# A change to a kernel

A Trainium2 kernel in raw Bass. Each change is traced through the code before it is run; then its result is given, and at the end why.

## The inputs

From the reference program:

~~~python
kernel_name = 'mk_decoder_postln_d1_seqx_r4_4ad5f7'
~~~

The reference program's inputs, by name, type and shape:

~~~text
x: float32 [16, 256, 256]
ctx_1024: float32 [16, 77, 256]
mask_BxSxS2_if1: int32 [16, 256, 77]
L0_attn_Wq: float32 [256, 1024]
L0_attn_Wk: float32 [256, 1024]
L0_attn_Wv: float32 [256, 1024]
L0_attn_Wo: float32 [1024, 256]
L0_attn_Wa: float32 [256, 16]
L0_attn_ba: float32 [16]
L0_xattn_Wq: float32 [256, 256]
L0_xattn_bq: float32 [256]
L0_xattn_Wk: float32 [256, 256]
L0_xattn_bk: float32 [256]
L0_xattn_Wv: float32 [256, 256]
L0_xattn_bv: float32 [256]
L0_xattn_Wo: float32 [256, 256]
L0_xattn_bo: float32 [256]
L0_ffn_router_w: float32 [8, 256]
L0_ffn_gate_w: float32 [8, 256, 512]
L0_ffn_gate_b: float32 [8, 512]
L0_ffn_up_w: float32 [8, 256, 512]
L0_ffn_up_b: float32 [8, 512]
L0_ffn_down_w: float32 [8, 512, 256]
L0_ffn_down_b: float32 [8, 256]
~~~

## The kernel

This version passes the check below. Parts that the changes do not touch are left out, as marked.

~~~python
from contextlib import ExitStack
import concourse.bass as bass
from concourse import mybir
F32 = mybir.dt.float32
F32R = mybir.dt.float32r
BF16 = mybir.dt.bfloat16
I32 = mybir.dt.int32
U32 = mybir.dt.uint32
ALU = mybir.AluOpType
ACT = mybir.ActivationFunctionType
AX = mybir.AxisListType
P = 128
LN_EPS = 1e-5
META = 4
# ... lines 15 to 24 left out
        self.E, _, self.FF = gate_w.shape
# ... lines 26 to 34 left out
        D, KC, NB, S2, E = sh.D, sh.KC, sh.NB, sh.S2, sh.E
# ... lines 36 to 39 left out
        def sb(name, shape, dt=F32):
            return ctx.enter_context(nc.sbuf_tensor(name, shape, dt))
# ... lines 42 to 55 left out
        self.KC, self.D, self.E, self.ROWS, self.CB = KC, D, E, ROWS, CB
# ... lines 57 to 85 left out
        first = 2 * (n - 5) * P
        rows = P + self.block_rows(2 * (n - 5) + 1)
# ... lines 88 to 100 left out
        for col, b_in in ((self.bq_col, bq), (self.bk_col, bk)):
            sp.dma_start(col[:], b_in.rearrange("(k p) -> p k", p=P), allow_slow_non_contiguous=True).then_inc(loaded, 16)
        for rows, b_in in ((self.bv_rows, bv), (self.bo_rows, bo)):
# ... lines 104 to 108 left out
def linear_attention(nc, sh, cross, x, wq, wk, wv, wo, wa, ba, x1_dram, x1_bo_dram):
    B, N, D, H, DH, NB, KC, PAIRS = sh.B, sh.N, sh.D, sh.H, sh.DH, sh.NB, sh.KC, sh.PAIRS
    PW = H * DH
    HALF = PW // 2
# ... lines 113 to 115 left out
    TRI = N + P
    DECAY_SHIFT, EPS, Z_FLOOR = 2.0, 1e-6, -80.0
    with ExitStack() as ctx:
        def sb(name, shape, dt=F32):
            return ctx.enter_context(nc.sbuf_tensor(name, shape, dt))
        def ps(name, shape, dt=F32):
            return ctx.enter_context(nc.psum_tensor(name, shape, dt))
        def sem(name):
            return sh.semaphore(nc, name)
# ... lines 125 to 132 left out
        ones, upto = sb("a_ones", [P, P]), sb("a_upto", [P, P])
# ... lines 134 to 146 left out
        probs, key_sum = sb("a_probs", [P, 2, TRI]), sb("a_key_sum", [P, 2, P])
# ... lines 148 to 164 left out
        ident_ready, consts_ready = sem("a_ident_ready"), sem("a_consts_ready")
        consts_step = sem("a_consts_step")
# ... lines 167 to 701 left out
def cross_attention(nc, sh, cross, x1_dram, x1_bo_dram, mask, x2_dram, sum_dram, logits_all):
    B, N, D, H, NB, KC, S2, E = sh.B, sh.N, sh.D, sh.H, sh.NB, sh.KC, sh.S2, sh.E
    DK = D // H
    ROWS = B * S2
    CB = -(-ROWS // P)
    SEQS = 4
    KCOLS = SEQS * S2
    PAD = 80
    HH = H // 2
    TILES = P // 32
# ... lines 712 to 719 left out
    with ExitStack() as ctx:
        def sb(name, shape, dt=F32):
            return ctx.enter_context(nc.sbuf_tensor(name, shape, dt))
        def ps(name, shape, dt=F32):
            return ctx.enter_context(nc.psum_tensor(name, shape, dt))
        def sem(name):
            return sh.semaphore(nc, name)
# ... lines 727 to 738 left out
        probs = [[sb(f"b_probs{n}_{blk}", [P, H, PAD]) for blk in range(NB)] for n in range(2)]
        top, den, rden = ([[sb(f"b_{x}{n}_{blk}", [P, H]) for blk in range(NB)] for n in range(2)]
                          for x in ("top", "den", "rden"))
# ... lines 742 to 746 left out
        minus_rstd, shift = sb("b_minus_rstd", [P, NB]), sb("b_shift", [P, NB])
        x2, x2T = sb("b_x2", [P, NB, D]), sb("b_x2T", [P, KC, N])
        spare = sb("b_spare", [P, D + META])
# ... lines 750 to 759 left out
        consts_ready, probs_cleared, v_cleared = sem("b_consts_ready"), sem("b_probs_cleared"), sem("b_v_cleared")
# ... lines 761 to 803 left out
        def _(sp):
# ... lines 805 to 819 left out
            def load_v(b, par):
# ... lines 821 to 824 left out
                for h, k0, k1, row, slot in value_pieces():
                    col = h % (HH // 2) * DK
# ... lines 827 to 866 left out
        def _(pool):
# ... lines 868 to 875 left out
            def shift(b, par, blk):
# ... lines 877 to 905 left out
        def _(act):
            def keep_k(n):
# ... lines 908 to 910 left out
                for side in range(HT):
                    ins = act.activation(k_all[:, t, c * SEQS:(c + 1) * SEQS, side, :], k_cols, ACT.Identity,
# ... lines 913 to 919 left out
            def keep_q(b):
# ... lines 921 to 923 left out
                for t in range(KC):
                    ins = act.activation(qT[:, t, :], ps_m[:, t, :], ACT.Identity, bias=bq_col[:, t:t + 1])
# ... lines 926 to 944 left out
            def normalise(b):
# ... lines 946 to 952 left out
                for blk in range(NB):
                    ins = act.activation(shift[:, blk:blk + 1], mv[:, blk, 0:1], ACT.Copy, scale=minus_rstd[:, blk:blk + 1])
# ... lines 955 to 959 left out
                for blk in range(NB):
                    ins = act.activation(x2[:, blk, :], resid[:, blk, :], ACT.Identity, bias=shift[:, blk:blk + 1],
                                         scale=rstd[:, blk:blk + 1])
# ... lines 963 to 1015 left out
        def _(vec):
            def k_bank(t):
                return k_banks[0] if t == 0 else ps_t[:, 0, :]
            def keep_first_k(t):
                vec.wait_ge(k_begun, t + 1)
                for side in range(HT):
                    ins = vec.tensor_scalar(k_now[0][:, t, side, :], k_bank(t)[:, 0:S2], bk_col[:, t:t + 1],
                                            pair_mask[:, side:side + 1], ALU.add, ALU.mult)
                ins.then_inc(k_first, 1)
            def keep_k_of_four():
                for t in range(KC):
                    k_cols = k_bank(t)[:, S2:KCOLS].rearrange("p (b s) -> p b s", s=S2)
                    for side in range(HT):
                        ins = vec.tensor_scalar(k_all[:, t, 1:SEQS, side, :], k_cols, bk_col[:, t:t + 1],
# ... lines 1030 to 1035 left out
            def keep_scores(b, par, blk):
# ... lines 1037 to 1043 left out
                for r in range(TILES):
                    ins = vec.scalar_tensor_tensor(
# ... lines 1046 to 1050 left out
                vec.tensor_reduce(top[par][blk][:], probs[par][blk][:, :, 0:S2], AX.X, ALU.max).then_inc(top_done, 1)
            def sums(b, par, blk):
                n = unit(b, blk)
                vec.wait_ge(exp_done, n + 1)
                vec.tensor_reduce(den[par][blk][:], probs[par][blk][:, :, 0:S2], AX.X, ALU.add).then_inc(den_done, 1)
                vec.wait_ge(den_done, n + 1)
                vec.reciprocal(rden[par][blk][:], den[par][blk][:]).then_inc(rden_done, 1)
            def add_residual(b):
# ... lines 1059 to 1062 left out
                vec.tensor_tensor(resid[:], ps_o[:], x_bo[:], ALU.add).then_inc(y_kept, 1)
            def statistics(b):
# ... lines 1065 to 1069 left out
                for blk in range(NB):
                    ins = vec.bn_aggr(mv[:, blk, :], stats[:, blk, :])
                ins.then_inc(var_ready, 1)
# ... lines 1073 to 1102 left out
        def _(pe):
# ... lines 1104 to 1166 left out
            def turn_probs(b, par, blk, groups):
# ... lines 1168 to 1171 left out
                flat = probs[par][blk][:].rearrange("p h k -> p (h k)")
# ... lines 1173 to 1261 left out
class Plan:
    def __init__(self, sh):
        self.T, self.HALF = 512, 256
        self.SHIFT = self.T.bit_length() - 1
        self.TOKENS = sh.B * sh.N
        self.BLOCKS = self.TOKENS // P
        self.BIGS = 2 * self.TOKENS // self.T
        self.HALVES = self.halves_needed(sh.E)
        self.TILES = self.BIGS + self.HALVES
        self.ROWS = self.BIGS * self.T + self.HALVES * self.HALF
        self.COLS = self.ROWS // P
# ... lines 1273 to 1275 left out
        for spare in range(self.BIGS + 1):
# ... lines 1277 to 1283 left out
    def blocks(self, t):
        return (self.T if not isinstance(t, int) or t < self.BIGS else self.HALF) // P
    def first_block(self, t):
        if not isinstance(t, int) or t <= self.BIGS:
            return t * (self.T // P)
        return (self.BIGS * self.T + (t - self.BIGS) * self.HALF) // P
    def blocks_of_parity(self, t, turn):
        if not isinstance(t, int) or t < self.BIGS:
            return self.T // P * (turn + 1)
        return (self.BIGS // 2 * self.T + (turn + 1 - self.BIGS // 2) * self.HALF) // P
def route_tokens(nc, sh, plan, logits, slot_col, slot_row, x2_dram, expert_of, tile_table):
    E, D = sh.E, sh.D
    NBK, T, HALF, BIGS, TILES = plan.BLOCKS, plan.T, plan.HALF, plan.BIGS, plan.TILES
    with ExitStack() as ctx:
        def sb(name, shape, dt=F32):
            return ctx.enter_context(nc.sbuf_tensor(name, shape, dt))
        def sem(name):
# ... lines 1301 to 1327 stand in the diff
        block = ctx.enter_context(nc.Block())
        @block.sync
        def _(sp):
            sp.wait_ge(meta_ready, 1)
            sp.dma_start(x2_dram[0:plan.TOKENS, D:D + META].rearrange("(n p) m -> p n m", p=P), meta[:]).then_inc(meta_stored, 16)
            sp.wait_ge(meta_stored, 16)
        @block.gpsimd
        def _(pool):
            pool.iota(order_i[:], pattern=[[-1, E]], base=E, channel_multiplier=0).then_inc(consts_step, 1)
# ... lines 1337 to 1356 stand in the diff
            def link(ins):
                steps[0] += 1
                ins.then_inc(step, 1)
                vec.wait_ge(step, steps[0])
            def over(cols):
# ... lines 1362 to 1465 stand in the diff
    blocks, first_block = plan.blocks, plan.first_block
    TB, FC = T // P, FF // P
    NBK, COLS = plan.BLOCKS, plan.COLS
    HOT = 8
    BATCHES = 2 * NBK // HOT
    with ExitStack() as ctx:
        def sb(name, shape, dt=F32):
            return ctx.enter_context(nc.sbuf_tensor(name, shape, dt))
        def ps(name, shape, dt=F32):
            return ctx.enter_context(nc.psum_tensor(name, shape, dt))
        def sem(name):
            return sh.semaphore(nc, name)
# ... lines 1478 to 1480 left out
        where = sb("e_where", [1, 2], I32)
        gu_raw = [sb(f"e_gu_raw{n}", [P, KC, 2 * FF]) for n in range(2)]
        dn_raw = [sb(f"e_dn_raw{n}", [P, FC, D]) for n in range(2)]
        gu_hi, gu_lo = ([sb(f"e_gu_{x}{n}", [P, KC, 2 * FF], F32R) for n in range(2)] for x in ("hi", "lo"))
# ... lines 1485 to 1488 left out
        share = [sb(f"e_share{n}", [P, TB]) for n in range(2)]
        target = [sb(f"e_target{n}", [P, TB], U32) for n in range(2)]
        spare_i, spare = sb("e_spare_i", [P, -(-COLS // TB), TB], I32), sb("e_spare", [P, -(-COLS // TB) * TB])
        used = sb("e_used", [P, COLS])
# ... lines 1493 to 1498 stand in the diff
        xT_hi, xT_lo = ([sb(f"e_xT_{x}{n}", [P, KC, T], F32R) for n in range(2)] for x in ("hi", "lo"))
        gate = [sb(f"e_gate{n}", [P, T]) for n in range(2)]
        hid = [sb(f"e_hid{f}", [P, T]) for f in range(FC)]
        hid_hi, hid_lo = sb("e_hid_hi", [P, FC, T], F32R), sb("e_hid_lo", [P, FC, T], F32R)
        y_out = [sb(f"e_y_out{n}", [P, TB, D]) for n in range(2)]
        ps_x = [ps(f"e_ps_x{k}", [P, T]) for k in range(KC)]
        ps_g, ps_u, ps_y = ([ps(f"e_ps_{x}{n}", [P, 512]) for n in range(2)] for x in "guy")
        rows_loaded, table_turned, table_ready = sem("e_rows_loaded"), sem("e_table_turned"), sem("e_table_ready")
        where_loaded, sp_turns, pool_turns = sem("e_where_loaded"), sem("e_sp_turns"), sem("e_pool_turns")
        vec_turns = sem("e_vec_turns")
# ... lines 1509 to 1514 stand in the diff
            sems("e_gu_hi_done"), sems("e_gu_lo_done"), sems("e_dn_hi_done"), sems("e_dn_lo_done"))
        x_turned, x_hi, x_lo = sem("e_x_turned"), sem("e_x_hi"), sem("e_x_lo")
        gu_made, gate_done, hid_done, hid_hi_done, hid_lo_done = (
            sems("e_gu_made"), sems("e_gate_done"), sems("e_hid_done"), sems("e_hid_hi_done"), sems("e_hid_lo_done"))
        y_made, y_kept, y_scaled = sems("e_y_made"), sems("e_y_kept"), sem("e_y_scaled")
        share_step, share_ready, target_ready = sem("e_share_step"), sem("e_share_ready"), sem("e_target_ready")
        block = ctx.enter_context(nc.Block())
        GU_LOADS, B_LOADS = 2, 2
        def all_tiles(eng, tile):
            for t in range(2):
                tile(t, t, 0)
            with eng.Fori(1, (BIGS - 2) // 2) as i:
                for par in range(2):
                    tile(2 * i + par, par, i)
            for t in range(BIGS - 2, TILES):
                tile(t, t % 2, t // 2)
        def has(t, ahead):
            return not isinstance(t, int) or 0 <= t + ahead < TILES
# ... lines 1533 to 1535 left out
        def _(sp):
# ... lines 1537 to 1539 left out
            def experts(t, first, count, loads):
                sp.dma_start(where[0:1, 0:count], tile_table[0:1, bass.ds(t + first, count)]).then_inc(where_loaded, 16)
# ... lines 1542 to 1551 left out
            def load_biases(e, t, par):
# ... lines 1553 to 1557 left out
                sp.dma_start(dn_bias[par][:], down_b[bass.ds(e, 1), :].to_broadcast([P, D])).then_inc(b_loaded[par], 16)
            def tile(t, par, turn):
                if has(t, 2):
                    e_next, e = experts(t, 1, 2, t + 2)
                    sp.wait_ge(gu_lo_done[par], turn + 1)
# ... lines 1563 to 1577 left out
            for par in range(2):
                sp.wait_ge(y_stored[par], 16 * plan.blocks_of_parity(TILES - 1 - (TILES - 1 - par) % 2, (TILES - 1 - par) // 2))
        @block.gpsimd
        def _(pool):
            pool.iota(count_i[:], pattern=[[1, P]], base=0, channel_multiplier=0).then_inc(counts_ready, 1)
            pool.iota(number_i[:], pattern=[[P, NBK]], base=1, channel_multiplier=1).then_inc(counts_ready, 1)
            pool.iota(spare_i[:], pattern=[[0, -(-COLS // TB)], [P, TB]], base=plan.TOKENS + 1, channel_multiplier=1).then_inc(counts_ready, 1)
# ... lines 1585 to 1591 left out
            def low_parts(par, turn):
                pool.wait_ge(gu_hi_done[par], turn + 1)
                pool.sem_inc(pool_turns, 1)
                for k in range(KC):
                    for cols in (slice(0, FF), slice(FF, 2 * FF)):
                        ins = pool.tensor_tensor(gu_lo[par][:, k, cols], gu_raw[par][:, k, cols],
                                                 gu_hi[par][:, k, cols].bitcast(F32), ALU.subtract)
                ins.then_inc(gu_lo_done[par], 1)
            def add_rows(t, par, turn):
                pool.wait_ge(y_scaled, first_block(t + 1))
                pool.wait_ge(target_ready, t + 1)
                if has(t, -1):
                    pool.wait_ge(y_stored[1 - par], 16 * plan.blocks_of_parity(t - 1, turn - 1 + par))
                pool.sem_inc(pool_turns, 1)
                for blk in range(blocks(t)):
                    pool.indirect_dma_start(sum_dram, bass.IndirectOffsetOnAxis(target[par][:, blk:blk + 1], 0),
                                            y_out[par][:, blk, :], None, compute_op=ALU.add).then_inc(y_stored[par], 16)
            def tile(t, par, turn):
                if has(t, 1):
                    low_parts(1 - par, turn + par)
                if has(t, -1):
# ... lines 1613 to 1619 stand in the diff
            add_rows(TILES - 1, (TILES - 1) % 2, (TILES - 1) // 2)
        @block.scalar
        def _(act):
            def gu_high(t, par, turn):
# ... lines 1624 to 1626 left out
                act.copy(gu_hi[par][:], gu_raw[par][:]).then_inc(gu_hi_done[par], 1)
            def dn_high(t, par, turn):
# ... lines 1629 to 1631 left out
                act.copy(dn_hi[par][:], dn_raw[par][:]).then_inc(dn_hi_done[par], 1)
            def x_high(t, par):
                act.wait_ge(x_turned, t + 1)
                rows = blocks(t) * P
                for k in range(KC):
                    ins = act.copy(xT_hi[par][:, k, 0:rows], ps_x[k][:, 0:rows])
                ins.then_inc(x_hi, 1)
            def tile(t, par, turn):
                rows = blocks(t) * P
                def gates(f):
# ... lines 1642 to 1645 left out
                def hid_high(f):
# ... lines 1647 to 1649 left out
                    act.copy(hid_hi[:, f, 0:rows], hid[f][:, 0:rows]).then_inc(hid_hi_done[n], 1)
                def scale_y(blk):
                    act.wait_ge(y_kept[blk % 2], rounds(t - 1) + blk // 2 + 1)
                    act.activation(y_out[1 - par][:, blk, :], y_out[1 - par][:, blk, :], ACT.Copy,
                                   scale=share[1 - par][:, blk:blk + 1]).then_inc(y_scaled, 1)
# ... lines 1655 to 1657 left out
                gates(0)
                gates(1)
# ... lines 1660 to 1669 left out
                gates(2)
                if has(t, 1):
                    dn_high(t + 1, 1 - par, turn + par)
                hid_high(2)
# ... lines 1674 to 1681 stand in the diff
            all_tiles(act, tile)
            last = TILES - 1
            act.wait_ge(share_ready, TILES)
            for blk in range(blocks(last)):
                act.wait_ge(y_kept[blk % 2], rounds(last) + blk // 2 + 1)
                act.activation(y_out[last % 2][:, blk, :], y_out[last % 2][:, blk, :], ACT.Copy,
                               scale=share[last % 2][:, blk:blk + 1]).then_inc(y_scaled, 1)
        @block.vector
        def _(vec):
            def x_low(t, par):
                vec.wait_ge(x_hi, t + 1)
                rows = blocks(t) * P
                for k in range(KC):
                    ins = vec.tensor_tensor(xT_lo[par][:, k, 0:rows], ps_x[k][:, 0:rows], xT_hi[par][:, k, 0:rows].bitcast(F32),
                                            ALU.subtract)
                ins.then_inc(x_lo, 1)
            def keep_y(t, par, turn):
                if has(t, -2):
                    vec.wait_ge(y_stored[par], 16 * plan.blocks_of_parity(t - 2, turn - 1))
                vec.tensor_copy(target[par][:, 0:blocks(t)], token[:, bass.ds(first_block(t), blocks(t))]).then_inc(target_ready, 1)
                for blk in range(blocks(t)):
                    n = blk % 2
                    vec.wait_ge(y_made[n], rounds(t) + blk // 2 + 1)
                    vec.tensor_tensor(y_out[par][:, blk, :], ps_y[n][:, 0:D], dn_bias[par][:], ALU.add).then_inc(y_kept[n], 1)
            def dn_low(par, turn):
                vec.wait_ge(dn_hi_done[par], turn + 1)
                vec.sem_inc(vec_turns, 1)
                vec.tensor_tensor(dn_lo[par][:], dn_raw[par][:], dn_hi[par][:].bitcast(F32), ALU.subtract)\
                    .then_inc(dn_lo_done[par], 1)
            def shares(t, par):
# ... lines 1712 to 1714 left out
                vec.scalar_tensor_tensor(share[par][:, 0:nb], x_in[par][:, 0:nb, D + 2], expert_of[:, bass.ds(t, 1)],
                                         x_in[par][:, 0:nb, D], ALU.is_equal, ALU.mult).then_inc(share_step, 1)
                vec.wait_ge(share_step, t + 1)
                vec.tensor_tensor(share[par][:, 0:nb], share[par][:, 0:nb], x_in[par][:, 0:nb, D + 1], ALU.add).then_inc(share_ready, 1)
# ... lines 1719 to 1723 left out
            def tile(t, par, turn):
                rows = blocks(t) * P
                def hidden(f):
# ... lines 1727 to 1730 left out
                    vec.scalar_tensor_tensor(hid[f][:, 0:rows], ps_u[n][:, 0:rows], bias[par][:, 1, f:f + 1], gate[n][:, 0:rows],
                                             ALU.add, ALU.mult).then_inc(hid_done[n], 1)
                def hid_low(f):
                    n, m = f % 2, t * (FC // 2) + f // 2
                    vec.wait_ge(hid_hi_done[n], m + 1)
                    vec.tensor_tensor(hid_lo[:, f, 0:rows], hid[f][:, 0:rows], hid_hi[:, f, 0:rows].bitcast(F32), ALU.subtract)\
# ... lines 1737 to 1746 left out
                for f in range(2, FC):
                    hidden(f)
                    hid_low(2 * f - 4)
# ... lines 1750 to 1771 stand in the diff
            vec.scalar_tensor_tensor(token[:], ps_u[0][:, 0:COLS], -1.0, used[:], ALU.add, ALU.add).then_inc(token_kept, 1)
# ... lines 1773 to 1781 stand in the diff
        def _(pe):
            pe.wait_ge(rows_loaded, 32)
            pe.transpose(ps_y[0][:, 0:2 * E * FC], bias_rows[:], ident[0:2 * E * FC, 0:2 * E * FC]).then_inc(table_turned, 1)
            pe.wait_ge(table_ready, 1)
            def turn_x(t, par, turn):
                pe.wait_ge(x_loaded[par], 16 * plan.blocks_of_parity(t, turn))
# ... lines 1788 to 1792 left out
            def gate_up(t, par, f):
# ... lines 1794 to 1796 left out
                for out, first in ((ps_g[n], 0), (ps_u[n], FF)):
                    cols = slice(first + f * P, first + (f + 1) * P)
# ... lines 1799 to 1802 left out
            def down(t, par, turn):
# ... lines 1804 to 1806 left out
                for blk in range(blocks(t)):
                    n, rows = blk % 2, slice(blk * P, (blk + 1) * P)
                    pe.wait_ge(y_kept[n], rounds(t) + blk // 2)
                    todo = [p for f in range(FC) for p in ((hid_hi, dn_hi, f), (hid_hi, dn_lo, f), (hid_lo, dn_hi, f))]
                    for s, (h, w, f) in enumerate(todo):
                        mm = pe.matmul(ps_y[n][:, 0:D], h[:, f, rows], w[par][:, f, :], start=(s == 0), stop=(s == len(todo) - 1))
                    mm.then_inc(y_made[n], 1)
            def tile(t, par, turn):
                pe.wait_ge(x_lo, t + 1)
                pe.wait_ge(gu_lo_done[par], turn + 1)
# ... lines 1817 to 1819 left out
                    down(t - 1, 1 - par, turn - 1 + par)
                if has(t, 1):
                    turn_x(t + 1, 1 - par, turn + par)
# ... lines 1823 to 1828 stand in the diff
                                   start=(i == 0 and j == 0), stop=(i == BATCHES - 1 and j == HOT - 1))
                mm.then_inc(hot_used, 1)
            turn_x(0, 0, 0)
            all_tiles(pe, tile)
            down(TILES - 1, (TILES - 1) % 2, (TILES - 1) // 2)
def combine(nc, sh, plan, sum_dram, out):
    D, NBK = sh.D, plan.BLOCKS
    G = 4
    GROUPS = NBK // G
    ON_ACT = (0, 1)
    ON_VEC, ON_POOL = 2, 3
    with ExitStack() as ctx:
        def sb(name, shape, dt=F32):
            return ctx.enter_context(nc.sbuf_tensor(name, shape, dt))
        def sem(name):
            return sh.semaphore(nc, name)
        rows = [sb(f"f_rows{i}", [P, G, D]) for i in range(GROUPS)]
        stats, mv = sb("f_stats", [P, NBK, 6]), sb("f_mv", [P, NBK, 2])
        ln_var, rstd, shift = sb("f_ln_var", [P, NBK]), sb("f_rstd", [P, NBK]), sb("f_shift", [P, NBK])
# ... lines 1848 to 1869 left out
        def _(vec):
            def statistics(i):
# ... lines 1872 to 1876 left out
                for j in range(G):
                    ins = vec.bn_aggr(mv[:, i * G + j, :], stats[:, i * G + j, :])
                ins.then_inc(var_ready, 1)
            def normalise(i):
# ... lines 1881 to 1884 left out
                vec.tensor_scalar(rows[i][:, ON_VEC, :], rows[i][:, ON_VEC, :], mv[:, n, 0:1], rstd[:, n:n + 1],
                                  ALU.subtract, ALU.mult).then_inc(vec_done, 1)
# ... lines 1887 to 1892 left out
        def _(act):
            act.preload_act_table_set("natural_log_exp_and_others")
            act.wait_ge(eps_ready, 1)
            def root(i):
# ... lines 1897 to 1899 left out
                act.activation(rstd[:, cols(i)], ln_var[:, cols(i)], ACT.Exp, scale=-0.5).then_inc(rstd_ready, 1)
            def normalise(i):
                act.wait_ge(shift_ready, i + 1)
                for j in ON_ACT:
                    n = i * G + j
                    ins = act.activation(rows[i][:, j, :], rows[i][:, j, :], ACT.Identity, bias=shift[:, n:n + 1], scale=rstd[:, n:n + 1])
                ins.then_inc(act_done, 1)
# ... lines 1907 to 1912 left out
        def _(pool):
            pool.memset(eps_col[:], LN_EPS).then_inc(eps_ready, 1)
            for i in range(GROUPS):
# ... lines 1916 to 1918 left out
                pool.tensor_scalar(rows[i][:, ON_POOL, :], rows[i][:, ON_POOL, :], mv[:, n, 0:1], rstd[:, n:n + 1],
                                   ALU.subtract, ALU.mult).then_inc(pool_done, 1)
def decoder_layer(nc, x, ctx_1024, mask, Wq, Wk, Wv, Wo, Wa, ba, xWq, xbq, xWk, xbk, xWv, xbv, xWo, xbo,
                  router_w, gate_w, gate_b, up_w, up_b, down_w, down_b, out):
    with ExitStack() as ctx:
        sh = Shapes(x, Wq, ctx_1024, gate_w)
        plan = Plan(sh)
        x1_dram = nc.dram_tensor("x1_rows", list(x.shape), F32).ap()
        x1_bo_dram = nc.dram_tensor("x1_bo_rows", list(x.shape), F32).ap()
        x2_dram = nc.dram_tensor("x2_rows", [plan.TOKENS + plan.T, sh.D + META], F32).ap()
# ... lines 1929 to 1935 stand in the diff
        linear_attention(nc, sh, cross, x, Wq, Wk, Wv, Wo, Wa, ba, x1_dram, x1_bo_dram)
        sh.end_stage(nc)
        logits_all = sb("logits_all", [P, plan.BLOCKS, sh.E])
        cross_attention(nc, sh, cross, x1_dram, x1_bo_dram, mask, x2_dram, sum_dram, logits_all)
        sh.end_stage(nc)
        route_tokens(nc, sh, plan, logits_all, slot_col, slot_row, x2_dram, expert_of, tile_table)
        run_experts(nc, sh, plan, cross.ident, x2_dram, slot_col, slot_row, expert_of, tile_table,
                    gate_w, gate_b, up_w, up_b, down_w, down_b, sum_dram)
        combine(nc, sh, plan, sum_dram, out)
# ... lines 1945 to 1960 left out
~~~

## The check

Each version is built for the chip and then run in the instruction-level simulator with its race detector on. The run must end, and the outputs must be finite and agree with the reference within bounds. A version can fail by a data race, a semaphore race, a deadlock, NaN or inf, wrong values, a read of memory that it has not written, or a refusal by the build. The simulator fills memory that was never written with NaN and refuses most reads of bytes that still belong to an earlier tile.

## Change 1, to the kernel above

~~~diff
--- before.py
+++ after.py
@@ -1301,27 +1301,29 @@
             return sh.semaphore(nc, name)
         shifted, probs, rest = sb("r_shifted", [P, NBK, E]), sb("r_probs", [P, NBK, E]), sb("r_rest", [P, NBK, E])
         same, key = sb("r_same", [P, NBK, E]), sb("r_key", [P, NBK, E])
-        picked = [sb(f"r_picked{k}", [P, NBK, E]) for k in range(2)]
-        both = sb("r_both", [P, NBK, E])
+        picked = sb("r_picked", [P, 2, NBK, E])
+        both = sb("r_both", [P, NBK, E], BF16)
         top, tot = [sb(f"r_top{k}", [P, NBK]) for k in range(2)], sb("r_tot", [P, NBK])
         col, rcol = sb("r_col", [P, NBK]), sb("r_rcol", [P, NBK])
         order = sb("r_order", [P, E])
         order_i = sb("r_order_i", [P, E], I32)
-        in_big = sb("r_in_big", [P, NBK, E])
+        in_big, key_both = sb("r_in_big", [P, NBK, E]), sb("r_key_both", [P, 2, NBK, E])
         tile_no, tile_no_i = sb("r_tile_no", [P, TILES]), sb("r_tile_no_i", [P, TILES], I32)
-        before, ones = sb("r_before", [P, P]), sb("r_ones", [P, P])
-        sums = [sb(f"r_sums{k}", [P, NBK, E]) for k in range(2)]
-        in_block, rank = sb("r_in_block", [P, NBK, E]), sb("r_rank", [P, NBK, E])
-        slot_f, slot_i = sb("r_slot_f", [P, NBK]), sb("r_slot_i", [P, NBK], I32)
+        reached = sb("r_reached", [P, TILES, E - 1])
+        before, ones = sb("r_before", [P, P], BF16), sb("r_ones", [P, P], BF16)
+        within, within_two, always = sb("r_within", [P, E, NBK]), sb("r_within_two", [P, 2, E]), sb("r_always", [P, 2 * E])
+        running, rank = sb("r_running", [P, E, NBK]), sb("r_rank", [P, E, NBK])
+        slot_f, slot_i = sb("r_slot_f", [P, 2, NBK]), sb("r_slot_i", [P, 2, NBK], I32)
         full_i, extra, some = sb("r_full_i", [P, E], I32), sb("r_extra", [P, E]), sb("r_some", [P, E])
-        kinds = [sb(f"r_kinds{k}", [P, 3, E]) for k in range(2)]
-        base, fits, used = sb("r_base", [P, 2]), sb("r_fits", [P, 2, E]), sb("r_used", [P, 2, E])
-        ends = [sb(f"r_ends{k}", [P, 2, E]) for k in range(2)]
+        bigs, rests, left = sb("r_bigs", [P, 3, E]), sb("r_rests", [P, 2, E]), sb("r_left", [P, 2, E])
+        full_sum, rest_sums = sb("r_full_sum", [P, 1]), sb("r_rest_sums", [P, 2, E])
+        used, ends = sb("r_used", [P, 2, E]), sb("r_ends", [P, 2, E])
         firsts, limit, shift = sb("r_firsts", [P, 2, E]), sb("r_limit", [P, E]), sb("r_shift", [P, E])
         gates = [sb(f"r_gates{k}", [P, NBK]) for k in range(2)]
         meta = sb("r_meta", [P, NBK, META])
-        ps_rank = ctx.enter_context(nc.psum_tensor("r_ps_rank", [P, 2, NBK * E], F32))
+        ps_rank = ctx.enter_context(nc.psum_tensor("r_ps_rank", [P, 2, 512], F32))[:, :, 0:E * NBK]
         consts_step, consts_ready, step = sem("r_consts_step"), sem("r_consts_ready"), sem("r_step")
+        floats_ready = sem("r_floats_ready")
         shifted_done, exp_done, picks_ready, ranked = (
             sem("r_shifted_done"), sem("r_exp_done"), sem("r_picks_ready"), sem("r_ranked"))
         meta_ready, meta_stored = sem("r_meta_ready"), sem("r_meta_stored")
@@ -1337,20 +1339,28 @@
             pool.iota(tile_no_i[:, 0:BIGS], pattern=[[1, BIGS]], base=0, channel_multiplier=0).then_inc(consts_step, 1)
             pool.iota(tile_no_i[:, BIGS:TILES], pattern=[[1, TILES - BIGS]], base=0, channel_multiplier=0).then_inc(consts_step, 1)
             pool.memset(ones[:], 1.0).then_inc(consts_step, 1)
-            pool.wait_ge(consts_step, 4)
+            pool.memset(within[:], 1.0).then_inc(consts_step, 1)
+            pool.memset(within_two[:], 1.0).then_inc(consts_step, 1)
+            pool.memset(always[:], 1.0).then_inc(consts_step, 1)
+            pool.wait_ge(consts_step, 7)
+            pool.memset(within[:, :, 0:1], 0.0).then_inc(consts_ready, 1)
+            pool.memset(within_two[:, :, 0:1], 0.0).then_inc(consts_ready, 1)
             pool.affine_select(out=before[:], in_=ones[:], compare_op=ALU.is_gt, fill=0.0, base=0,
                                pattern=[[1, P]], channel_multiplier=-1).then_inc(consts_ready, 1)
         @block.scalar
         def _(act):
+            act.wait_ge(consts_step, 3)
+            act.copy(order[:], order_i[:]).then_inc(floats_ready, 1)
+            act.copy(tile_no[:], tile_no_i[:]).then_inc(floats_ready, 1)
             act.wait_ge(shifted_done, 1)
             act.activation(probs[:], shifted[:], ACT.Exp).then_inc(exp_done, 1)
         @block.tensor
         def _(pe):
             pe.wait_ge(picks_ready, 1)
-            pe.wait_ge(consts_ready, 1)
-            flat = both[:].rearrange("p n e -> p (n e)")
-            pe.matmul(ps_rank[:, 0, :], before[:], flat, start=True, stop=True)
-            pe.matmul(ps_rank[:, 1, :], ones[:], flat, start=True, stop=True).then_inc(ranked, 1)
+            pe.wait_ge(consts_ready, 3)
+            by_expert = both[:].rearrange("p n e -> p e n")
+            pe.matmul(ps_rank[:, 1, :], ones[:], by_expert, start=True, stop=True).then_inc(ranked, 1)
+            pe.matmul(ps_rank[:, 0, :], before[:], by_expert, start=True, stop=True).then_inc(ranked, 1)
         @block.vector
         def _(vec):
             steps = [0]
@@ -1362,104 +1372,79 @@
                 return cols.unsqueeze(2).to_broadcast([P, NBK, E])
             def each_block(row):
                 return row.unsqueeze(1).to_broadcast([P, NBK, E])
-            vec.wait_ge(consts_ready, 1)
-            link(vec.tensor_copy(order[:], order_i[:]))
-            link(vec.tensor_copy(tile_no[:], tile_no_i[:]))
             link(vec.tensor_reduce(col[:], logits[:], AX.X, ALU.max))
             vec.tensor_tensor(shifted[:], logits[:], over(col[:]), ALU.subtract).then_inc(shifted_done, 1)
             vec.wait_ge(exp_done, 1)
             link(vec.tensor_reduce(col[:], probs[:], AX.X, ALU.add))
             link(vec.reciprocal(rcol[:], col[:]))
             link(vec.tensor_tensor(probs[:], probs[:], over(rcol[:]), ALU.mult))
-            for k, left in ((0, probs), (1, rest)):
-                link(vec.tensor_reduce(top[k][:], left[:], AX.X, ALU.max))
-                link(vec.tensor_tensor(same[:], left[:], over(top[k][:]), ALU.is_equal))
+            vec.wait_ge(floats_ready, 2)
+            for k, pool_of in ((0, probs), (1, rest)):
+                link(vec.tensor_reduce(top[k][:], pool_of[:], AX.X, ALU.max))
+                link(vec.tensor_tensor(same[:], pool_of[:], over(top[k][:]), ALU.is_equal))
                 link(vec.tensor_tensor(key[:], same[:], each_block(order[:]), ALU.mult))
                 link(vec.tensor_reduce(col[:], key[:], AX.X, ALU.max))
-                link(vec.tensor_tensor(picked[k][:], key[:], over(col[:]), ALU.is_equal))
+                link(vec.tensor_tensor(picked[:, k, :, :], key[:], over(col[:]), ALU.is_equal))
                 if k == 0:
-                    link(vec.tensor_scalar(meta[:, :, 2], col[:], -1.0, float(E), ALU.mult, ALU.add))
-                    link(vec.scalar_tensor_tensor(rest[:], picked[0][:], -2.0, probs[:], ALU.mult, ALU.add))
-            link(vec.tensor_tensor(both[:], picked[0][:], picked[1][:], ALU.add))
-            vec.tensor_tensor(tot[:], top[0][:], top[1][:], ALU.add).then_inc(picks_ready, 1)
-            vec.wait_ge(picks_ready, 1)
+                    vec.tensor_scalar(meta[:, :, 2], col[:], -1.0, float(E), ALU.mult, ALU.add)
+                    link(vec.scalar_tensor_tensor(rest[:], picked[:, 0, :, :], -2.0, probs[:], ALU.mult, ALU.add))
+            vec.tensor_tensor(both[:], picked[:, 0, :, :], picked[:, 1, :, :], ALU.add).then_inc(picks_ready, 1)
+            link(vec.tensor_tensor(tot[:], top[0][:], top[1][:], ALU.add))
             link(vec.tensor_scalar(tot[:], tot[:], 1e-9, None, ALU.add))
             link(vec.reciprocal(rcol[:], tot[:]))
+            vec.wait_ge(consts_ready, 3)
+            vec.wait_ge(ranked, 1)
+            totals_of_blocks = ps_rank[:, 1, :]
+            link(vec.tensor_tensor_scan(running[:].rearrange("p e n -> p (e n)"), within[:].rearrange("p e n -> p (e n)"),
+                                        totals_of_blocks, 0.0, ALU.mult, ALU.add))
+            rows = running[:, :, NBK - 1]
+            vec.wait_ge(ranked, 2)
+            link(vec.tensor_tensor(rank[:].rearrange("p e n -> p (e n)"), running[:].rearrange("p e n -> p (e n)"), totals_of_blocks, ALU.subtract))
+            link(vec.tensor_tensor(rank[:].rearrange("p e n -> p (e n)"), rank[:].rearrange("p e n -> p (e n)"), ps_rank[:, 0, :], ALU.add))
+            full, long, short = bigs[:, 0, :], rests[:, 0, :], rests[:, 1, :]
+            link(vec.tensor_copy(full_i[:], rows))
+            link(vec.tensor_scalar(full_i[:], full_i[:], plan.SHIFT, None, ALU.logical_shift_right))
+            link(vec.tensor_copy(full, full_i[:]))
+            link(vec.scalar_tensor_tensor(extra[:], full, -float(T), rows, ALU.mult, ALU.add))
+            vec.tensor_reduce(full_sum[:], full, AX.X, ALU.add)
+            vec.tensor_scalar(some[:], extra[:], 0.0, None, ALU.is_gt)
+            link(vec.tensor_scalar(long, extra[:], float(HALF), None, ALU.is_gt))
+            link(vec.tensor_tensor(short, some[:], long, ALU.subtract))
+            link(vec.tensor_tensor_scan(rest_sums[:].rearrange("p k e -> p (k e)"), always[:], rests[:].rearrange("p k e -> p (k e)"),
+                                        full_sum[:, 0:1], ALU.mult, ALU.add))
+            link(vec.scalar_tensor_tensor(bigs[:, 1:3, :], rest_sums[:], float(BIGS), rests[:], ALU.is_le, ALU.mult))
+            vec.tensor_reduce(used[:, 0, :], bigs[:].rearrange("p k e -> p e k"), AX.X, ALU.add)
+            link(vec.tensor_tensor(left[:], rests[:], bigs[:, 1:3, :], ALU.subtract))
+            link(vec.scalar_tensor_tensor(used[:, 1, :], left[:, 0, :], 2.0, left[:, 1, :], ALU.mult, ALU.add))
+            link(vec.tensor_tensor_scan(ends[:].rearrange("p k e -> p (k e)"), within_two[:].rearrange("p k e -> p (k e)"),
+                                        used[:].rearrange("p k e -> p (k e)"), 0.0, ALU.mult, ALU.add))
+            link(vec.tensor_tensor(firsts[:], ends[:], used[:], ALU.subtract))
+            vec.tensor_scalar(limit[:], used[:, 0, :], float(T), None, ALU.mult)
+            link(vec.tensor_scalar(shift[:], firsts[:, 1, :], float(HALF), float(BIGS * T), ALU.mult, ALU.add))
+            link(vec.tensor_tensor(shift[:], shift[:], limit[:], ALU.subtract))
+            link(vec.scalar_tensor_tensor(firsts[:, 0, :], firsts[:, 0, :], float(T), shift[:], ALU.mult, ALU.subtract))
+            by_block = rank[:].rearrange("p e n -> p n e")
+            link(vec.tensor_tensor(in_big[:], by_block, each_block(limit[:]), ALU.is_lt))
+            vec.tensor_tensor(key[:], by_block, each_block(shift[:]), ALU.add)
+            link(vec.tensor_tensor(in_big[:], in_big[:], each_block(firsts[:, 0, :]), ALU.mult))
+            link(vec.tensor_tensor(key[:], key[:], in_big[:], ALU.add))
+            link(vec.tensor_tensor(key_both[:], picked[:], key[:].unsqueeze(1).to_broadcast([P, 2, NBK, E]), ALU.mult))
+            link(vec.tensor_reduce(slot_f[:], key_both[:], AX.X, ALU.add))
+            link(vec.tensor_copy(slot_i[:], slot_f[:]))
+            link(vec.tensor_scalar(slot_i[:], slot_i[:], P.bit_length() - 1, None, ALU.logical_shift_right))
+            link(vec.tensor_copy(slot_col[:], slot_i[:]))
+            link(vec.scalar_tensor_tensor(slot_row[:], slot_col[:], -float(P), slot_f[:], ALU.mult, ALU.add))
+            for n, tiles in enumerate((slice(0, BIGS), slice(BIGS, TILES))):
+                wide = [P, tiles.stop - tiles.start, E - 1]
+                vec.tensor_tensor(reached[:, tiles, :], tile_no[:, tiles].unsqueeze(2).to_broadcast(wide),
+                                  ends[:, n, 0:E - 1].unsqueeze(1).to_broadcast(wide), ALU.is_ge)
+            link(vec.tensor_reduce(expert_of[:], reached[:], AX.X, ALU.add))
+            link(vec.tensor_copy(tile_table[:], expert_of[0:1, :]))
             for k in range(2):
                 link(vec.tensor_tensor(gates[k][:], top[k][:], rcol[:], ALU.mult))
             link(vec.tensor_tensor(meta[:, :, 0], gates[0][:], gates[1][:], ALU.subtract))
             link(vec.tensor_copy(meta[:, :, 3], gates[0][:]))
             vec.tensor_copy(meta[:, :, 1], gates[1][:]).then_inc(meta_ready, 1)
-            vec.wait_ge(ranked, 1)
-            link(vec.tensor_copy(in_block[:], ps_rank[:, 0, :].rearrange("p (n e) -> p n e", e=E)))
-            link(vec.tensor_copy(sums[0][:], ps_rank[:, 1, :].rearrange("p (n e) -> p n e", e=E)))
-            a, b = sums
-            d = 1
-            while d < NBK:
-                link(vec.tensor_copy(b[:, 0:d, :], a[:, 0:d, :]))
-                link(vec.tensor_tensor(b[:, d:NBK, :], a[:, d:NBK, :], a[:, 0:NBK - d, :], ALU.add))
-                a, b = b, a
-                d *= 2
-            link(vec.tensor_tensor(rank[:], a[:], ps_rank[:, 1, :].rearrange("p (n e) -> p n e", e=E), ALU.subtract))
-            link(vec.tensor_tensor(rank[:], rank[:], in_block[:], ALU.add))
-            def running_sums(pair, count):
-                have, other = pair
-                d = 1
-                while d < E:
-                    link(vec.tensor_copy(other[:, 0:count, 0:d], have[:, 0:count, 0:d]))
-                    link(vec.tensor_tensor(other[:, 0:count, d:E], have[:, 0:count, d:E], have[:, 0:count, 0:E - d], ALU.add))
-                    have, other = other, have
-                    d *= 2
-                return have
-            rows = a[:, NBK - 1, :]
-            full, long, short = (kinds[0][:, n, :] for n in range(3))
-            link(vec.tensor_copy(full_i[:], rows))
-            link(vec.tensor_scalar(full_i[:], full_i[:], plan.SHIFT, None, ALU.logical_shift_right))
-            link(vec.tensor_copy(full, full_i[:]))
-            link(vec.scalar_tensor_tensor(extra[:], full, -float(T), rows, ALU.mult, ALU.add))
-            link(vec.tensor_scalar(some[:], extra[:], 0.0, None, ALU.is_gt))
-            link(vec.tensor_scalar(long, extra[:], float(HALF), None, ALU.is_gt))
-            link(vec.tensor_tensor(short, some[:], long, ALU.subtract))
-            link(vec.tensor_copy(used[:, 0, :], full))
-            link(vec.tensor_copy(used[:, 1, :], short))
-            link(vec.scalar_tensor_tensor(used[:, 1, :], long, 2.0, used[:, 1, :], ALU.mult, ALU.add))
-            totals = running_sums(kinds, 3)
-            kept = used[:, 0, :]
-            link(vec.tensor_copy(base[:, 0:1], totals[:, 0, E - 1:E]))
-            link(vec.tensor_tensor(base[:, 1:2], totals[:, 0, E - 1:E], totals[:, 1, E - 1:E], ALU.add))
-            for n in range(2):
-                link(vec.tensor_scalar(fits[:, n, :], totals[:, n + 1, :], base[:, n:n + 1], float(BIGS), ALU.add, ALU.is_le))
-            link(vec.tensor_scalar(limit[:], extra[:], float(HALF), None, ALU.is_gt))
-            link(vec.tensor_tensor(some[:], some[:], limit[:], ALU.subtract))
-            link(vec.tensor_tensor(fits[:, 0, :], fits[:, 0, :], limit[:], ALU.mult))
-            link(vec.tensor_tensor(fits[:, 1, :], fits[:, 1, :], some[:], ALU.mult))
-            for n in range(2):
-                link(vec.tensor_tensor(kept, kept, fits[:, n, :], ALU.add))
-                link(vec.scalar_tensor_tensor(used[:, 1, :], fits[:, n, :], float(n - 2), used[:, 1, :], ALU.mult, ALU.add))
-            link(vec.tensor_copy(ends[0][:], used[:]))
-            a = running_sums(ends, 2)
-            link(vec.tensor_tensor(firsts[:], a[:], used[:], ALU.subtract))
-            link(vec.tensor_scalar(limit[:], used[:, 0, :], float(T), None, ALU.mult))
-            link(vec.tensor_scalar(shift[:], firsts[:, 1, :], float(HALF), float(BIGS * T), ALU.mult, ALU.add))
-            link(vec.tensor_tensor(shift[:], shift[:], limit[:], ALU.subtract))
-            link(vec.scalar_tensor_tensor(firsts[:, 0, :], firsts[:, 0, :], float(T), shift[:], ALU.mult, ALU.subtract))
-            link(vec.tensor_tensor(in_big[:], rank[:], each_block(limit[:]), ALU.is_lt))
-            link(vec.tensor_tensor(in_big[:], in_big[:], each_block(firsts[:, 0, :]), ALU.mult))
-            link(vec.tensor_tensor(rank[:], rank[:], each_block(shift[:]), ALU.add))
-            link(vec.tensor_tensor(rank[:], rank[:], in_big[:], ALU.add))
-            for k in range(2):
-                link(vec.tensor_tensor(key[:], picked[k][:], rank[:], ALU.mult))
-                link(vec.tensor_reduce(slot_f[:], key[:], AX.X, ALU.add))
-                link(vec.tensor_copy(slot_i[:], slot_f[:]))
-                link(vec.tensor_scalar(slot_i[:], slot_i[:], P.bit_length() - 1, None, ALU.logical_shift_right))
-                link(vec.tensor_copy(slot_col[k][:], slot_i[:]))
-                link(vec.scalar_tensor_tensor(slot_row[k][:], slot_col[k][:], -float(P), slot_f[:], ALU.mult, ALU.add))
-            for n, tiles in enumerate((slice(0, BIGS), slice(BIGS, TILES))):
-                link(vec.tensor_scalar(expert_of[:, tiles], tile_no[:, tiles], a[:, n, 0:1], None, ALU.is_ge))
-                for e in range(1, E - 1):
-                    link(vec.scalar_tensor_tensor(expert_of[:, tiles], tile_no[:, tiles], a[:, n, e:e + 1],
-                                                  expert_of[:, tiles], ALU.is_ge, ALU.add))
-            link(vec.tensor_copy(tile_table[:], expert_of[0:1, :]))
 def run_experts(nc, sh, plan, ident, x2_dram, slot_col, slot_row, expert_of, tile_table, gate_w, gate_b, up_w, up_b, down_w, down_b, sum_dram):
     E, D, FF, KC = sh.E, sh.D, sh.FF, sh.KC
     T, BIGS, TILES = plan.T, plan.BIGS, plan.TILES
@@ -1493,6 +1478,7 @@
         count_i, count = sb("e_count_i", [P, P], I32), sb("e_count", [P, P])
         number_i, number = sb("e_number_i", [P, NBK], I32), sb("e_number", [P, NBK])
         row_hot = [sb(f"e_row_hot{n}", [P, HOT, P], F32R) for n in range(2)]
+        col_is = [sb(f"e_col_is{n}", [P, HOT, COLS]) for n in range(2)]
         col_hot = [sb(f"e_col_hot{n}", [P, HOT, COLS], F32R) for n in range(2)]
         token = sb("e_token", [P, COLS])
         index = [sb(f"e_index{n}", [P, TB], U32) for n in range(2)]
@@ -1509,6 +1495,7 @@
         gu_loaded, dn_loaded, b_loaded = sems("e_gu_loaded"), sems("e_dn_loaded"), sems("e_b_loaded")
         x_loaded, y_stored = sems("e_x_loaded"), sems("e_y_stored")
         counts_ready, count_step = sem("e_counts_ready"), sem("e_count_step")
+        hot_marked, row_ready = sem("e_hot_marked"), sem("e_row_ready")
         hot_ready, hot_used, token_kept, index_ready = (
             sem("e_hot_ready"), sem("e_hot_used"), sem("e_token_kept"), sems("e_index_ready"))
         gu_hi_done, gu_lo_done, dn_hi_done, dn_lo_done = (
@@ -1613,7 +1600,6 @@
                     add_rows(t - 1, 1 - par, turn - 1 + par)
                 if has(t, 2):
                     gather_rows(t + 2, par, turn + 1)
-            low_parts(0, 0)
             gather_rows(0, 0, 0)
             gather_rows(1, 1, 0)
             all_tiles(pool, tile)
@@ -1674,8 +1660,21 @@
                 for f in range(3, FC):
                     gates(f)
                     hid_high(f)
+            act.wait_ge(counts_ready, 3)
+            act.copy(count[:], count_i[:]).then_inc(count_step, 1)
+            act.copy(number[:], number_i[:]).then_inc(count_step, 1)
+            act.copy(spare[:], spare_i[:].rearrange("p c k -> p (c k)")).then_inc(count_step, 1)
             act.wait_ge(table_turned, 1)
             act.copy(bias_table[:].rearrange("p n e f -> p (n e f)"), ps_y[0][:, 0:2 * E * FC]).then_inc(table_ready, 1)
+            act.wait_ge(count_step, 3)
+            for i in range(BATCHES):
+                first = i % (BATCHES // 2) * HOT
+                act.wait_ge(hot_marked, i + 1)
+                if i >= 2:
+                    act.wait_ge(hot_used, i - 1)
+                for j in range(HOT):
+                    ins = act.activation(col_hot[i % 2][:, j, :], col_is[i % 2][:, j, :], ACT.Copy, scale=number[:, first + j:first + j + 1])
+                ins.then_inc(hot_ready, 1)
             gu_high(0, 0, 0)
             dn_high(0, 0, 0)
             x_high(0, 0)
@@ -1750,22 +1749,17 @@
                     hid_low(2 * f - 3)
                 if has(t, 1):
                     dn_low(1 - par, turn + par)
-            vec.wait_ge(counts_ready, 3)
-            vec.tensor_copy(count[:], count_i[:]).then_inc(count_step, 1)
-            vec.tensor_copy(number[:], number_i[:]).then_inc(count_step, 1)
-            vec.tensor_copy(spare[:], spare_i[:].rearrange("p c k -> p (c k)")).then_inc(count_step, 1)
             vec.wait_ge(count_step, 3)
             for i in range(BATCHES):
                 k, first = i // (BATCHES // 2), i % (BATCHES // 2) * HOT
                 if i >= 2:
                     vec.wait_ge(hot_used, i - 1)
+                vec.tensor_tensor(col_is[i % 2][:], count[:, 0:COLS].unsqueeze(1).to_broadcast([P, HOT, COLS]),
+                                  slot_col[:, k, first:first + HOT].unsqueeze(2).to_broadcast([P, HOT, COLS]), ALU.is_equal)\
+                    .then_inc(hot_marked, 1)
                 vec.tensor_tensor(row_hot[i % 2][:], count[:].unsqueeze(1).to_broadcast([P, HOT, P]),
-                                  slot_row[k][:, first:first + HOT].unsqueeze(2).to_broadcast([P, HOT, P]), ALU.is_equal)
-                for j in range(HOT):
-                    n = first + j
-                    ins = vec.tensor_scalar(col_hot[i % 2][:, j, :], count[:, 0:COLS], slot_col[k][:, n:n + 1],
-                                            number[:, n:n + 1], ALU.is_equal, ALU.mult)
-                ins.then_inc(hot_ready, 1)
+                                  slot_row[:, k, first:first + HOT].unsqueeze(2).to_broadcast([P, HOT, P]), ALU.is_equal)\
+                    .then_inc(row_ready, 1)
             vec.wait_ge(hot_used, BATCHES)
             vec.scalar_tensor_tensor(used[:], ps_u[0][:, 0:COLS], 0.0, spare[:, 0:COLS], ALU.is_equal, ALU.mult).then_inc(token_kept, 1)
             vec.wait_ge(token_kept, 1)
@@ -1773,9 +1767,11 @@
             vec.wait_ge(token_kept, 2)
             tile_index(0, 0)
             tile_index(1, 1)
+            vec.wait_ge(gu_hi_done[0], 1)
+            vec.tensor_tensor(gu_lo[0][:], gu_raw[0][:], gu_hi[0][:].bitcast(F32), ALU.subtract).then_inc(gu_lo_done[0], 1)
+            dn_low(0, 0)
             x_low(0, 0)
             shares(0, 0)
-            dn_low(0, 0)
             all_tiles(vec, tile)
             keep_y(TILES - 1, (TILES - 1) % 2, (TILES - 1) // 2)
         @block.tensor
@@ -1823,6 +1819,7 @@
                 for f in range(2, FC):
                     gate_up(t, par, f)
             for i in range(BATCHES):
+                pe.wait_ge(row_ready, i + 1)
                 pe.wait_ge(hot_ready, i + 1)
                 for j in range(HOT):
                     mm = pe.matmul(ps_u[0][:, 0:COLS], row_hot[i % 2][:, j, :], col_hot[i % 2][:, j, :],
@@ -1929,7 +1926,7 @@
         sum_dram = nc.dram_tensor("sum_rows", [plan.TOKENS + plan.T, sh.D], F32).ap()
         def sb(name, shape, dt=F32):
             return ctx.enter_context(nc.sbuf_tensor(name, shape, dt))
-        slot_col, slot_row = ([sb(f"slot_{x}{k}", [P, plan.BLOCKS]) for k in range(2)] for x in ("col", "row"))
+        slot_col, slot_row = (sb(f"slot_{x}", [P, 2, plan.BLOCKS]) for x in ("col", "row"))
         expert_of = sb("expert_of", [P, plan.TILES])
         tile_table = sb("tile_table", [1, plan.TILES], I32)
         cross = CrossInputs(nc, sh, ctx, ctx_1024, mask, xWq, xbq, xWk, xbk, xWv, xbv, xWo, xbo, router_w)
~~~

### Trace

1. Hunks in order.
 - Route buffers: `picked` is one [P,2,NBK,E] tensor; `both`, `before`, `ones` become BF16; new `key_both`, `reached`, `within`, `within_two`, `always`, `running`, `bigs`, `rests`, `left`, `full_sum`, `rest_sums`. `ps_rank` becomes [P,2,512] F32, sliced. New semaphore `floats_ready`.
 - Pool and Act constants: `consts_step` goes to 7, `consts_ready` to 3; Act makes `order` and `tile_no`.
 - PE: two matmuls, each incrementing `ranked`, in e-major order.
 - Vector routing: scans replace the doubling sums, and several instructions lose `link`.
 - Experts: `col_is`, `hot_marked`, `row_ready`; Act makes the count floats and `col_hot`; Vector makes the first `gu_lo[0]`; `low_parts(0, 0)` leaves Pool.
 - `slot_col` and `slot_row` become [P,2,BLOCKS].

2. Constants. Pool's `consts_step` increments are three iotas and four memsets (`ones`, `within`, `within_two`, `always`), which makes 7, and `pool.wait_ge(consts_step, 7)` matches. Then two column memsets and the `affine_select` give `consts_ready` = 3. Could Act's `consts_step >= 3` be met before an iota ends? All increments come from Pool; each Q7 core works through instructions in order and an instruction completes when all eight cores are done, so the third increment follows the three iotas. Vector reads `order` after `vec.wait_ge(floats_ready, 2)`, the full count.

3. PSUM. One row of `ps_rank` is 512 x 4 = 2048 bytes, one bank. Row 1 is written first and gives `ranked` = 1; row 0 gives 2. Vector's scan reads row 1 while PE may still write row 0. Is this a collision? The rows lie in different banks, and the Trainium skill's PSUM page states that different banks run clean. Row 0 is read only after `vec.wait_ge(ranked, 2)`. The BF16 operands hold 0 and 1 and accumulate in FP32, so counts are exact.

4. Scan values. With `within` zero at n = 0, state = within*state + total restarts per expert, so `running` is the inclusive sum and `rank` = running - total + in-block count, as before. `rest_sums` starts at `full_sum` and runs over long, then short; the old form added base 0 (all full) and base 1 (all full plus all long). These agree. `used[:, 1]` = 2*left long + left short equals the old subtraction of 2*fits0 and 1*fits1. `ends` restarts at e = 0 of each kind through `within_two`. The arithmetic is preserved.

5. Unlinked Vector instructions, one by one. `link` increments `step` and makes Vector wait for it.
 - `meta[:, :, 2]` reads `col`; the linked `rest` follows before `col` is rewritten. Vector is a strict FIFO, so that wait covers the earlier one.
 - `both` carries `picks_ready`; PE waits for it.
 - `full_sum` and `some` are followed by the linked `long`, ahead of `short` and the scan.
 - `used[:, 0, :]` is followed by the linked `left`, ahead of the `ends` scan.
 - `limit` is followed by the linked `shift` before `limit` is read.
 - `key` (rank + shift) is followed by the linked `in_big` product before `key` is read.
 Each of these has a later linked instruction between writer and reader.

6. The last unlinked pair is in the tile table:
 `vec.tensor_tensor(reached[:, tiles, :], ..., ALU.is_ge)` for n = 0 and n = 1, then
 `link(vec.tensor_reduce(expert_of[:], reached[:], AX.X, ALU.add))`.
 Trip n = 0 writes `reached[:, 0:BIGS, :]`; trip n = 1 writes `reached[:, BIGS:TILES, :]`. Neither increments a semaphore. The next Vector instruction reads all of `reached`. Is there a wait between them? `link` calls `ins.then_inc(step, 1)` and then `vec.wait_ge`, so its wait comes after the reduce, not before it. The previous wait belongs to `slot_row`, issued before both writes. Nothing stands between the n = 1 write and the reduce.

7. Does same-engine order close step 6? The Trainium skill's VectorE page says that the drain does not make a same-engine read after write safe, and reports stale tails with no semaphore between two consecutive Vector instructions. For n = 0 one other Vector instruction intervenes; for n = 1 none does. The removed code linked each `expert_of` step, and that wait went with it. This is an unordered read after write of `reached[:, BIGS:TILES, :]`, on every run.

8. Expert batches. At i = 0 and 1 Vector marks `col_is` and makes `row_hot`; Act waits `hot_marked >= i + 1`, makes `col_hot`, and increments `hot_ready`. PE waits both `row_ready` and `hot_ready`. At i = 2 Vector rewrites `col_is[0]` after `hot_used >= 1`, which implies that Act had finished reading it; Act's own `hot_used >= 1` protects `col_hot[0]`. The last trip has the same shape with `hot_used >= BATCHES - 2`. No cycle appears: PE waits on Vector and Act for batch i, while they wait only for batch i - 2.

9. Start of experts. `count`, `number` and `spare` come from Act after `counts_ready >= 3`; both Act and Vector wait `count_step >= 3`. Act's `gu_high(0, 0, 0)` follows its batches, and Vector waits `gu_hi_done[0] >= 1` before the whole `gu_lo[0]` subtraction. Later increments of `gu_lo_done[0]` come from Pool after `gu_hi_done[0] >= 2`; SP waits for the first `gu_lo_done` before its next load. Removing `low_parts(0, 0)` also removes one `pool_turns` increment; any waits on it are in left-out lines, so nothing is concluded there.

10. Operands. `key_both` takes `picked` and a broadcast `key` over three free dimensions; `picked` is contiguous and `key` merges to a zero step plus one run, so two free dimensions suffice. The scans have at most one PSUM input. The matmul's moving operand is 3-D against a 2-D output with equal element counts; the printed lines give no refusal. The SBUF total cannot be formed from these lines.

11. Weighing. The arithmetic and the cross-engine handshakes hold where printed. The fault met on every schedule is the unsynchronised write and read of `reached` in adjacent Vector instructions, which the race detector should report before any value is compared. Build refusal over the operand shapes is a lesser risk. The forecast is a data race on `reached`.

Verdict before the run: it fails with a data race (chance of passing: 7 in 100).

### Result

The version failed with a data race.

~~~text
RaceCondition: Single-core race (core 0)
READ(r_reached) without proper synchronization with prior op WRITE(r_reached) which is DVE instruction #1154, but this READ is only synchronized with DVE instructions through #1153.
Prior Instruction I-16069 : DVE TensorTensor wait:S[r_step]>=45 out=[dt.float32@r_reached_set:[[161, 128], [1, 112]]] in=[dt.float32@r_tile_no_set:[[23, 128], [1, 16], [0, 7]], dt.float32@r_ends_set:[[16, 128], [0, 16], [1, 7]]] op=AluOpType.is_ge 
Current Instruction I-16071 : DVE TensorReduce out=[dt.float32@expert_of_set:[[23, 128], [1, 23]]] in=[dt.float32@r_reached_set:[[161, 128], [7, 23], [1, 7]]] op=AluOpType.add axis=AxisListType.X  update:S[r_step]++1
~~~

## Trying a fix

Step 6 found it: I-16071 is the reduce. The prior write, I-16069 (DVE #1154), with 16 tiles by 7 and 112 elements, is the n = 0 trip rather than step 7's n = 1; both lack a wait. Linking both writes supplies one for each.

~~~diff
--- before.py
+++ after.py
@@ -1437,6 +1437,6 @@
             for n, tiles in enumerate((slice(0, BIGS), slice(BIGS, TILES))):
                 wide = [P, tiles.stop - tiles.start, E - 1]
-                vec.tensor_tensor(reached[:, tiles, :], tile_no[:, tiles].unsqueeze(2).to_broadcast(wide),
-                                  ends[:, n, 0:E - 1].unsqueeze(1).to_broadcast(wide), ALU.is_ge)
+                link(vec.tensor_tensor(reached[:, tiles, :], tile_no[:, tiles].unsqueeze(2).to_broadcast(wide),
+                                       ends[:, n, 0:E - 1].unsqueeze(1).to_broadcast(wide), ALU.is_ge))
             link(vec.tensor_reduce(expert_of[:], reached[:], AX.X, ALU.add))
             link(vec.tensor_copy(tile_table[:], expert_of[0:1, :]))
~~~

Each write of `reached` now increments `step`, and Vector waits for that count before the reduce is issued. `link` counts its own steps, so the later counts follow and no space is added. The other unlinked Vector writes have a linked instruction before their reader. What remains is the expert stage, which the first run did not reach: removing `low_parts(0, 0)` takes one `pool_turns` increment away, and a wait on that count could now hang. Chance of passing: 80 in 100.

The patched version passed the check.

The run confirms that the linked writes clear the race, and the expert stage ends without the feared hang on `pool_turns`, a guess at left-out lines; the patched version was not run on a chip. The patch cures the fault with more order than needed: a link on the last write would cover both. "have a linked instruction before their reader" is false of writes that carry a semaphore of their own, such as `both`: `picks_ready` orders PE's read.

## Why change 1 failed

The checker's rule decides: a read needs a semaphore wait or an explicit drain that covers its writer, even on the same engine. Before the change each `expert_of` instruction was linked. Vector being a strict FIFO, a wait on the second write covers the first.

The Trainium skill's VectorE page agrees that the drain does not protect such a read, but measured one intervening Vector instruction as removing the staleness. That fits the pair named, so the checker is stricter there than that measurement. The second write has none between, yet the reduce reads the first write's elements before reaching it; harm on a chip is unclear and was not run.

The trace in hindsight. The trace's forecast was right. Step 6 decided it.

Step 7 is too narrow in "unordered read after write of `reached[:, BIGS:TILES, :]`": the first write is unordered too, and is the one named. The intervening instruction did not satisfy the checker. Step 11 repeats this with "adjacent Vector instructions".

Step 5 closes too widely with "Each of these has a later linked instruction between writer and reader": `both` is read by PE, and its own `picks_ready` orders that read, not a later link. Its ordering is sound all the same.

Step 8 is false in "they wait only for batch i - 2": Act also waits `hot_marked, i + 1`, batch i from Vector. There is still no cycle, since Vector waits only `hot_used, i - 1`.

Step 9 leaves `pool_turns` waits to left-out lines, and step 10 leaves operand legality open. The patched version keeps those lines, so its pass settles both for this check.

To carry over. When links are removed from a chain of Vector instructions, check for each unlinked writer that a wait on it, or on a later Vector compute instruction, stands before its first reader on each engine and before what it reads is rewritten (as with `col`); on Vector itself an explicit drain serves as well; a link on the reader itself comes too late.
